# A change to a kernel

A Trainium2 kernel in raw Bass. Each change is traced through the code before it is run; then its result is given, and at the end why.

## The inputs

From the reference program:

~~~python
kernel_name = 'mk_decoder_postln_d1_seqx_r2_d1cd95'
~~~

The reference program's inputs, by name, type and shape:

~~~text
x: float32 [4, 1024, 512]
ctx_1024: float32 [4, 1024, 512]
L0_attn_wq: float32 [512, 1024]
L0_attn_wk: float32 [512, 1024]
L0_attn_wv: float32 [512, 1024]
L0_attn_wo: float32 [1024, 512]
L0_attn_rel_emb: float32 [32, 16]
L0_xattn_Wq: float32 [512, 512]
L0_xattn_bq: float32 [512]
L0_xattn_Wk: float32 [512, 512]
L0_xattn_bk: float32 [512]
L0_xattn_Wv: float32 [512, 512]
L0_xattn_bv: float32 [512]
L0_xattn_Er: float32 [1024, 32]
L0_ffn_Wg: float32 [512, 16]
L0_ffn_bg: float32 [16]
L0_ffn_w1: float32 [16, 512, 512]
L0_ffn_b1: float32 [16, 1]
L0_ffn_w2: float32 [16, 512, 512]
L0_ffn_b2: float32 [16, 1]
L0_ffn_w3: float32 [16, 512, 512]
L0_ffn_b3: float32 [16, 1]
~~~

## The kernel

This version passes the check below. Parts that the changes do not touch are left out, as marked.

~~~python
from contextlib import ExitStack
import numpy as np
import concourse.bass as bass
from concourse import mybir
F32 = mybir.dt.float32
F32R = mybir.dt.float32r
U32 = mybir.dt.uint32
ALU = mybir.AluOpType
ACT = mybir.ActivationFunctionType
AX = mybir.AxisListType
P = 128
S, D = 1024, 512
DC = D // P
ST = S // P
HALF = 512
HEADS = 16
DKV = 64
PAIRS = HEADS // 2
INNER = HEADS * DKV
IC = INNER // P
BUCKETS = 32
LINE = 2 * S
TOEP = 2 * S - P
DH = 32
QUADS = HEADS * DH // P
HPQ = P // DH
VW = DH + 2
LEAD = 6
XSCALE = float(DH) ** -0.5
E, TOPK = 16, 128
EPS = 1e-5
BIG = 3.0e38
EXTRA = 2
WXN = 3 * DC * P + EXTRA
def decoder_layer(nc, x, xT, cT, wqkv, wo, rel, onehot, wx, bv, erT, wg, bg, w1, b1, w2, b2, w3, b3,
                  row_base, ident_in, out):
    B = x.shape[0]
    ROWS = B * E
    with ExitStack() as ctx:
        def dram(name, shape):
            return nc.dram_tensor(name, shape, F32, kind="Internal").ap()
        lines_d = dram("lines_d", [HEADS, LINE])
        rows_d = dram("rows_d", [HEADS, P, LINE])
        skew_d = dram("skew_d", [HPQ * ST, P * S])
        x2_d = dram("x2_d", [B * S, D])
        y_d = dram("y_d", [B * S, D])
        logit_d = dram("logit_d", [B, E, S])
        def sem(name):
            return ctx.enter_context(nc.semaphore(name))
        psum = ctx.enter_context(nc.psum_tensor("psum", [P, 8, HALF], F32))
        SLOT = [psum[:, 0:2, :].rearrange("p a n -> p (a n)"), psum[:, 2:4, :].rearrange("p a n -> p (a n)")]
        PT = [psum[:, 4, :], psum[:, 5, :]]
        OB = [psum[:, 6, :], psum[:, 7, :]]
# ... lines 54 to 73 left out
        scores_ready = sem("scores_ready")
        rel_ready = sem("rel_ready")
        pt_for_act = sem("pt_for_act")
        pt_for_dve = sem("pt_for_dve")
        o_ready = sem("o_ready")
# ... lines 79 to 86 left out
        evac_by_act = sem("evac_by_act")
        evac_by_dve = sem("evac_by_dve")
        y_added = sem("y_added")
        probs_ready = sem("probs_ready")
        pt_by_act = sem("pt_by_act")
        pt_by_dve = sem("pt_by_dve")
        o_free = sem("o_free")
        norm_ready = sem("norm_ready")
        logits_copied = sem("logits_copied")
        max_ready = sem("max_ready")
        var_ready = sem("var_ready")
        root_ready = sem("root_ready")
        rel_copied = sem("rel_copied")
        rel_buf_free = sem("rel_buf_free")
        rel_stored = [sem(f"rel_stored{i}") for i in range(4)]
        skew_loaded = [sem(f"skew_loaded{i}") for i in range(4)]
        skew_free = sem("skew_free")
        masked = sem("masked")
# ... lines 105 to 107 left out
        dve_self = sem("dve_self")
        def sbp(name, shape, dt=F32):
            return ctx.enter_context(nc.sbuf_tensor(name, shape, dt))
# ... lines 111 to 124 left out
        def sb(name, shape, dt=F32):
            return attn.enter_context(nc.sbuf_tensor(name, shape, dt))
# ... lines 127 to 136 left out
        stack = sb("stack", [P, 2 * HPQ, S], F32R)
        vt = sb("vt", [P, ST, 2, P])
        vx = sb("vx", [P, ST, HPQ, VW])
        sc = [sb(f"sc{i}", [P, S]) for i in range(3)]
        nmax = sb("nmax", [P, 4])
        pts = [sb(f"pts{i}", [P, ST, HALF]) for i in range(2)]
        ptx = [pts[i][:, 0:2, :].rearrange("p a n -> p (a n)") for i in range(2)]
        rs = sb("rs", [P, HALF])
        big = sb("big", [P, IC, S])
        relb = [big[:, i, :] for i in range(4)]
        skw = [big[:, 4 + i, :] for i in range(4)]
        er_stack = sb("er_stack", [P, S], F32R)
        bv_sb = sb("bv_sb", [P, D])
        rx = sb("rx", [P, 2])
# ... lines 151 to 154 left out
        HI, LO = (slice(0, DKV), slice(DKV, P)), (slice(DKV, P), slice(0, DKV))
# ... lines 156 to 161 left out
        block = attn.enter_context(nc.Block())
        def width(t):
            return P * (t + 1)
        CONSTS = [(ident[:, :], ident_in), (wg_sb[:, :, :], wg.rearrange("(c p) e -> p c e", p=P)),
                  (bg_sb[:, :], bg.rearrange("(e a) -> e a", a=1)),
                  (bias1[:, :], b1.rearrange("e a -> a e").to_broadcast([P, E])),
                  (bias2[:, :], b2.rearrange("e a -> a e").to_broadcast([P, E])),
# ... lines 169 to 172 left out
        NCONST = 16 * len(CONSTS)
        @block.sync
        def _(sp):
# ... lines 176 to 188 left out
            with sp.Fori(0, B) as b:
# ... lines 190 to 198 left out
                with sp.Fori(0, PAIRS) as hp:
# ... lines 200 to 204 left out
                    for i in range(2):
# ... lines 206 to 208 left out
                        skewed = base[:, P - 1:P - 1 + P * (LINE - 1)].rearrange("a (p n) -> (a p) n", n=LINE - 1)
                        sp.dma_start(table[i][:, :], skewed[:, 0:TOEP]).then_inc(table_loaded[i], 16)
                sp.wait_ge(ct_free, 1)
                sp.sem_inc(ct_free, -1)
                sp.dma_start(ct, cT[bass.ds(b, 1), :, :].rearrange("a p n -> (a p) n")
                             .rearrange("p (c n) -> p c n", c=DC)).then_inc(ct_loaded, 16)
                with sp.Fori(0, QUADS) as qd:
# ... lines 216 to 226 left out
                                             part[DH * h:DH * h + DH, :].bitcast(F32)
                                             ).then_inc(stacked[h], 16)
                    LAG = 3
                    for i in range(HPQ * ST + LAG):
                        if i < HPQ * ST:
                            w = width(i % ST)
                            sp.wait_ge(rel_copied, i + 1)
                            sp.dma_start(skew_d[i, 0:P * w].rearrange("(p n) -> p n", n=w),
                                         relb[i % 4][:, 0:w]).then_inc(rel_stored[i % 4], 16)
                        j = i - LAG
                        if j >= 0:
                            w = width(j % ST)
                            sp.wait_ge(rel_stored[j % 4], 16 * (j // 4 + 1))
                            sp.sem_inc(rel_buf_free, 1)
                            sp.wait_ge(skew_free, j + 1)
                            skewed = skew_d[j, P - 1:P - 1 + P * (w - 1)].rearrange("(p n) -> p n", n=w - 1)
                            src = bass.AP(tensor=skewed.tensor, offset=skewed.offset, ap=[[w - 1, P], [1, w]])
                            sp.dma_start(skw[j % 4][:, 0:w], src).then_inc(skew_loaded[j % 4], 16)
                    sp.sem_inc(rel_copied, -HPQ * ST)
                    sp.sem_inc(skew_free, -HPQ * ST)
                    for i in range(4):
                        sp.sem_inc(rel_stored[i], -16 * (HPQ * ST // 4))
                sp.wait_ge(x2_ready, 1)
                sp.sem_inc(x2_ready, -1)
                for dst in (x2_d, y_d):
# ... lines 252 to 260 left out
        def _(pool):
            pool.memset(vt[:, :, 0, DKV:P], 1.0)
            pool.memset(vt[:, :, 1, 0:DKV], 1.0)
            pool.memset(vx[:, :, :, DH:VW], 1.0).then_inc(ones_set, 1)
            with pool.Fori(0, B) as b:
                with pool.Fori(0, QUADS) as qd:
                    for i in range(HPQ * ST):
                        t = i % ST
                        pool.wait_ge(skew_loaded[i % 4], 16 * (i // 4 + 1))
                        last = skw[i % 4][:, P * t:P * t + P]
                        pool.affine_select(out=last, in_=last, compare_op=ALU.is_ge, fill=-BIG, base=0,
                                           pattern=[[-1, P]], channel_multiplier=1).then_inc(masked, 1)
                    for i in range(4):
                        pool.sem_inc(skew_loaded[i], -16 * (HPQ * ST // 4))
        @block.scalar
        def _(act):
            def exp_tile(k, buf, n):
                act.wait_ge(max_ready, k + 1)
                act.activation(sc[buf][:, 0:n], sc[buf][:, 0:n], ACT.Exp, bias=nmax[:, buf:buf + 1],
                               scale=-1.0).then_inc(probs_ready, 1)
            def root_of_variance():
                act.wait_ge(var_ready, 1)
                act.sem_inc(var_ready, -1)
                act.activation(root[:, :], veps[:, :], ACT.Sqrt).then_inc(root_ready, 1)
            def even_transposes():
                for t in range(0, ST, 2):
                    act.wait_ge(pt_for_act, t // 2 + 1)
                    act.copy(xt[:, :, P * t:P * t + P], PT[0].rearrange("p (c n) -> p c n", c=DC)
                             ).then_inc(pt_by_act, 1)
                act.sem_inc(pt_for_act, -(ST // 2))
            act.wait_ge(line_made, 1)
            act.copy(line_sb, psum[0:HEADS, 0:4, :]).then_inc(line_copied, 1)
            act.sem_inc(rel_buf_free, 4)
            act.wait_ge(const_loaded, NCONST)
            with act.Fori(0, B):
                with act.Fori(0, PAIRS):
# ... lines 297 to 307 left out
                    for h in range(2):
                        ins = act.copy(vt[:, 0:4, h, DKV * h:DKV * h + DKV],
                                       PT[0].rearrange("p (t h d) -> p t h d", t=4, h=2)[:, :, h, :])
                    ins.then_inc(evac_by_act, 1)
                    for k in range(2 * ST + 2):
                        if k >= 2:
                            j = k - 2
                            t = j % 4
                            act.wait_ge(pt_for_act, j + 1)
                            act.copy(pts[j // 4 % 2][:, 0:4, P * t:P * t + P],
                                     PT[0].rearrange("p (c n) -> p c n", c=4)).then_inc(pt_by_act, 1)
                        if k < 2 * ST:
                            exp_tile(k, k % 3, S)
# ... lines 321 to 324 left out
                with act.Fori(0, QUADS):
                    for n, hi in enumerate((q_hi, k_hi)):
                        act.wait_ge(proj_for_act, n + 1)
                        act.activation(hi, SLOT[n], ACT.Identity, bias=wx_sb[:, WXN - 2 + n:WXN - 1 + n]
                                       ).then_inc(hi_ready, 1)
                    act.sem_inc(proj_for_act, -2)
                    def copy_rel(i):
                        w = width(i % ST)
                        act.wait_ge(rel_ready, i + 1)
                        act.wait_ge(rel_buf_free, i + 1)
                        act.copy(relb[i % 4][:, 0:w], SLOT[0][:, 0:w]).then_inc(evac_by_act, 1)
                    for i in range(LEAD):
                        copy_rel(i)
                    for i in range(HPQ * ST):
                        if i + LEAD < HPQ * ST:
                            copy_rel(i + LEAD)
                        exp_tile(i, i % 3, width(i % ST))
                    act.sem_inc(max_ready, -HPQ * ST)
                    act.sem_inc(rel_ready, -HPQ * ST)
                    act.sem_inc(rel_buf_free, -HPQ * ST)
                root_of_variance()
                even_transposes()
        @block.vector
        def _(dve):
            def done(ins):
                ins.then_inc(dve_self, 1)
                dve.wait_ge(dve_self, 1)
                dve.sem_inc(dve_self, -1)
            def normalize_rows():
                for t in range(ST):
                    ins = dve.bn_aggr(mv[:, t, :], stats[:, t, :])
                done(ins)
                dve.tensor_scalar(veps[:, :], mv[:, :, 1], EPS, None, ALU.add).then_inc(var_ready, 1)
                dve.wait_ge(root_ready, 1)
                dve.sem_inc(root_ready, -1)
# ... lines 360 to 364 left out
                for t in range(ST):
                    dve.tensor_scalar(xr[:, t, :], xr[:, t, :], mv[:, t, 0:1], rstd[:, t:t + 1],
                                      ALU.subtract, ALU.mult).then_inc(norm_ready, 1)
            def odd_transposes():
                for t in range(1, ST, 2):
                    dve.wait_ge(pt_for_dve, t // 2 + 1)
                    dve.tensor_copy(xt[:, :, P * t:P * t + P], PT[1].rearrange("p (c n) -> p c n", c=DC)
                                    ).then_inc(pt_by_dve, 1)
                dve.sem_inc(pt_for_dve, -(ST // 2))
            dve.wait_ge(ones_set, 1)
# ... lines 375 to 378 left out
            with dve.Fori(0, B):
                with dve.Fori(0, PAIRS) as hp:
                    dve.wait_ge(hi_ready, 1)
                    for h in range(2):
                        ins = dve.tensor_tensor(q_st[h][LO[h], :], SLOT[0][HI[h], :],
                                                q_st[h][HI[h], :].bitcast(F32), ALU.subtract)
                    ins.then_inc(evac_by_dve, 1)
                    dve.wait_ge(hi_ready, 2)
                    dve.sem_inc(hi_ready, -2)
# ... lines 388 to 398 left out
                    for k in range(2 * ST + 3):
# ... lines 400 to 415 left out
                        if k >= 6 and (k - 6) % 4 == 0:
# ... lines 417 to 419 left out
                            o = OB[g % 2]
                            dve.wait_ge(o_ready, g + 1)
                            done(dve.reciprocal(rs[v0:v0 + DKV, :], o[s0:s0 + DKV, :]))
                            if g % 2 == 1:
                                dve.sem_inc(table_free[h], 1)
                            dst = big[v0:v0 + DKV, bass.ds(hp, 1), HALF * (g % 2):HALF * (g % 2) + HALF]
                            dve.tensor_tensor(dst.rearrange("p a n -> p (a n)"), o[v0:v0 + DKV, :],
                                              rs[v0:v0 + DKV, :], ALU.mult).then_inc(o_free, 1)
                    dve.sem_inc(scores_ready, -2 * ST)
                    dve.sem_inc(pt_for_dve, -2 * ST)
# ... lines 430 to 441 left out
                with dve.Fori(0, QUADS) as qd:
# ... lines 443 to 449 left out
                    for n in range(2):
                        dve.wait_ge(proj_for_dve, 1 + n)
                        for t in range(4):
                            ins = dve.tensor_tensor(
                                vx[:, 4 * n + t, :, 0:DH],
                                PT[n][:, P * t:P * t + P].rearrange("p (h d) -> p h d", h=HPQ),
                                bv_sb[:, bass.ds(qd * P, P)].rearrange("p (h d) -> p h d", h=HPQ), ALU.add)
                        ins.then_inc(evac_by_dve, 1)
                    dve.sem_inc(proj_for_dve, -2)
                    for i in range(HPQ * ST + 2):
                        if i < HPQ * ST:
                            w = width(i % ST)
                            dve.wait_ge(scores_ready, i + 1)
                            dve.wait_ge(masked, i + 1)
                            dve.tensor_tensor_reduce(sc[i % 3][:, 0:w], SLOT[1][:, 0:w], skw[i % 4][:, 0:w], -XSCALE,
                                                     BIG, ALU.add, ALU.min, nmax[:, i % 3:i % 3 + 1]
                                                     ).then_inc(max_ready, 1)
                        if 1 <= i < HPQ * ST + 1:
                            j = i - 1
                            w = width(j % ST)
                            dve.wait_ge(pt_for_dve, j + 1)
                            dve.tensor_copy(ptx[j % 2][:, 0:w], psum[:, 4:6, :].rearrange("p a n -> p (a n)")[:, 0:w]
                                            ).then_inc(pt_by_dve, 1)
                        if i >= 2:
                            j = i - 2
                            h, t = j // ST, j % ST
                            o = OB[j % 2]
                            dve.wait_ge(o_ready, j + 1)
                            done(dve.reciprocal(rx[:, j % 2:j % 2 + 1], o[:, DH:DH + 1]))
                            if i < HPQ * ST:
                                dve.sem_inc(skew_free, 1)
                            cols = xr[:, t, bass.ds(qd * P + DH * h, DH)]
                            dve.scalar_tensor_tensor(out=cols, in0=o[:, 0:DH], scalar=rx[:, j % 2:j % 2 + 1], in1=cols,
                                                     op0=ALU.mult, op1=ALU.add).then_inc(o_free, 1)
                    done(dve.drain())
                    dve.sem_inc(skew_free, 2)
                    dve.sem_inc(scores_ready, -HPQ * ST)
                    dve.sem_inc(masked, -HPQ * ST)
                    dve.sem_inc(pt_for_dve, -HPQ * ST)
                    dve.sem_inc(o_ready, -HPQ * ST)
                for t in range(ST):
                    ins = dve.bn_stats(stats[:, t, :], xr[:, t, :])
                done(ins)
# ... lines 493 to 505 left out
        def _(pe):
            def transpose_rows():
                for t in range(ST):
                    pe.wait_ge(norm_ready, t + 1)
                    if t >= 2:
                        pe.wait_ge(pt_by_dve if t % 2 else pt_by_act, t // 2)
                    for c in range(DC):
                        mm = pe.transpose(PT[t % 2][:, P * c:P * c + P], xr[:, t, P * c:P * c + P], ident[:, :])
                    mm.then_inc(pt_for_dve if t % 2 else pt_for_act, 1)
                pe.wait_ge(pt_by_act, ST // 2)
                pe.wait_ge(pt_by_dve, ST // 2)
                pe.sem_inc(pt_by_act, -(ST // 2))
                pe.sem_inc(pt_by_dve, -(ST // 2))
                pe.sem_inc(norm_ready, -ST)
# ... lines 520 to 526 left out
            with pe.Fori(0, B):
                pe.wait_ge(xt_loaded, 16)
                pe.sem_inc(xt_loaded, -16)
                with pe.Fori(0, PAIRS):
# ... lines 531 to 545 left out
                    for k in range(2 * ST + 3):
# ... lines 547 to 567 left out
                        if 2 <= k < 2 * ST + 2:
                            j = k - 2
                            if j == 0:
                                pe.wait_ge(evac_by_act, 1)
                                pe.sem_inc(evac_by_act, -1)
                                pe.wait_ge(evac_by_dve, 3)
                                pe.sem_inc(evac_by_dve, -3)
                                pe.sem_inc(w_free, 1)
                            pe.wait_ge(probs_ready, j + 1)
                            for half in range(2):
                                if j >= 1:
                                    pe.wait_ge(pt_by_dve if half else pt_by_act, j)
                                for c in range(4):
                                    col = P * (4 * half + c)
                                    mm = pe.transpose(PT[half][:, P * c:P * c + P], sc[j % 3][:, col:col + P],
                                                      ident[:, :])
                                mm.then_inc(pt_for_dve if half else pt_for_act, 1)
                    pe.sem_inc(probs_ready, -2 * ST)
                    pe.sem_inc(pt_by_act, -2 * ST)
                    pe.sem_inc(pt_by_dve, -2 * ST)
                    pe.sem_inc(o_free, -4)
                pe.wait_ge(o_free, 2)
                pe.wait_ge(wo_loaded, 16)
                pe.sem_inc(wo_loaded, -16)
# ... lines 592 to 604 left out
                with pe.Fori(0, QUADS):
                    def project(a, src):
                        for n in range(2):
                            for c in range(DC):
                                mm = pe.matmul(psum[:, 2 * a + n, :], wxw[:, a, c, :],
                                               src[:, c, HALF * n:HALF * n + HALF], start=(c == 0), stop=(c == DC - 1))
                        return mm
                    def relative(i):
                        h, t = i // ST, i % ST
                        w = width(t)
                        if t == 0:
                            pe.wait_ge(q_stacked[h], 64)
                            pe.sem_inc(q_stacked[h], -64)
                        if i >= 1:
                            pe.wait_ge(evac_by_act, i)
                            pe.sem_inc(rel_copied, 1)
                        for n in range(0, w, HALF):
                            m = min(HALF, w - n)
                            mm = pe.matmul(SLOT[0][:, n:n + m], stack[:, h, P * t:P * t + P],
                                           er_stack[:, S - w + n:S - w + n + m], start=True, stop=True)
                        mm.then_inc(rel_ready, 1)
                    pe.wait_ge(wx_loaded, 16)
                    pe.sem_inc(wx_loaded, -16)
                    project(0, xt).then_inc(proj_for_act, 1)
# ... lines 629 to 633 left out
                                mm = pe.matmul(PT[n][:, P * t:P * t + P], ct[:, c, tok:tok + P],
                                               wxw[:, 2, c, :], start=(c == 0), stop=(c == DC - 1))
                        mm.then_inc(proj_for_dve, 1)
                    pe.wait_ge(evac_by_dve, 1)
                    for i in range(LEAD):
                        relative(i)
                    for i in range(HPQ * ST + 2):
                        if i + LEAD < HPQ * ST:
                            relative(i + LEAD)
                        if i + LEAD == HPQ * ST:
                            pe.wait_ge(evac_by_act, HPQ * ST)
                            pe.sem_inc(evac_by_act, -HPQ * ST)
                            pe.sem_inc(rel_copied, 1)
                        if i < HPQ * ST:
                            h, t = i // ST, i % ST
                            w = width(t)
                            if i == 0:
                                pe.wait_ge(evac_by_dve, 4)
                                pe.sem_inc(evac_by_dve, -4)
                                pe.sem_inc(wx_free, 1)
                                pe.sem_inc(wo_free, 1)
                            elif i == 1:
                                pe.wait_ge(probs_ready, 1)
                            else:
                                pe.wait_ge(pt_by_dve, i - 1)
                            if t == 0:
                                pe.wait_ge(k_stacked[h], 64)
                                pe.sem_inc(k_stacked[h], -64)
                            for n in range(0, w, HALF):
                                m = min(HALF, w - n)
                                mm = pe.matmul(SLOT[1][:, n:n + m], stack[:, h, P * t:P * t + P],
                                               stack[:, HPQ + h, n:n + m], start=True, stop=True)
                            mm.then_inc(scores_ready, 1)
                        if i >= 2:
                            j = i - 2
                            pe.wait_ge(pt_by_dve, j + 1)
                            pe.wait_ge(o_free, j + 1)
                            t = j % ST
                            for c in range(t + 1):
                                mm = pe.matmul(OB[j % 2][:, 0:VW], ptx[j % 2][:, P * c:P * c + P],
                                               vx[:, c, j // ST, :], start=(c == 0), stop=(c == t))
                            mm.then_inc(o_ready, 1)
                        if 1 <= i < HPQ * ST + 1:
                            j = i - 1
                            pe.wait_ge(probs_ready, j + 1)
                            if j >= 1:
                                pe.wait_ge(pt_by_dve, j)
                            for c in range(j % ST + 1):
                                mm = pe.transpose(PT[c // 4][:, P * (c % 4):P * (c % 4) + P],
                                                  sc[j % 3][:, P * c:P * c + P], ident[:, :])
                            mm.then_inc(pt_for_dve, 1)
                    pe.sem_inc(probs_ready, -HPQ * ST)
                    pe.sem_inc(pt_by_dve, -HPQ * ST)
                    pe.sem_inc(o_free, -HPQ * ST)
                transpose_rows()
                pe.wait_ge(o_free, 2)
                for n in range(2):
                    for c in range(DC):
# ... lines 692 to 699 left out
        def sf(name, shape, dt=F32):
            return ffn.enter_context(nc.sbuf_tensor(name, shape, dt))
# ... lines 702 to 724 left out
        BANK = [psum[:, i, :] for i in range(8)]
# ... lines 726 to 748 left out
        def store_rows(sp, b):
            sp.wait_ge(fin_ready, b + 1)
            sp.dma_start(out[b].rearrange("(t p) d -> p t d", p=P), fin[b % 2][:, :, :]
                         ).then_inc(fin_stored[b % 2], 16)
        @block2.sync
        def _(sp):
            sp.dma_start(pr[:, :], logit_d.rearrange("b e n -> (b e) n")).then_inc(lg_loaded, 16)
            for n in range(2):
                sp.sem_inc(we_free[n], 1)
            with sp.Fori(0, E) as e:
                for n, w in enumerate((w1, w2, w3)):
                    sp.wait_ge(we_free[n], 1)
                    sp.sem_inc(we_free[n], -1)
                    sp.dma_start(w_e[n][:, :, :], w[bass.ds(e, 1), :, :].rearrange("a (c p) n -> p (a c) n", p=P)
                                 ).then_inc(we_loaded[n], 16)
            sp.wait_ge(experts_done, 1)
            for b in range(B):
                if b >= 2:
                    sp.wait_ge(fin_stored[b % 2], 16 * (b // 2))
                sp.dma_start(fin[b % 2][:, :, :], y_d[b * S:b * S + S, :].rearrange("(t p) d -> p t d", p=P)
                             ).then_inc(fin_loaded[b % 2], 16)
                if b >= 1:
                    store_rows(sp, b - 1)
            store_rows(sp, B - 1)
            for i in range(min(2, B)):
                sp.wait_ge(fin_stored[i], 16 * ((B + 1 - i) // 2))
        @block2.gpsimd
        def _(pool):
            def gather(e):
                pool.tensor_copy(idx_g[:, :], rows[:, :, bass.ds(e, 1)].rearrange("p b a -> p (b a)")
                                 ).then_inc(idx_copied, 1)
                pool.wait_ge(idx_copied, 1)
                pool.sem_inc(idx_copied, -1)
                for b in range(B):
                    pool.indirect_dma_start(tok[:, b, :], None, x2_d,
                                            bass.IndirectOffsetOnAxis(ap=idx_g[:, b:b + 1], axis=0)
                                            ).then_inc(gathered[b], 16)
            pool.wait_ge(picks_done, 1)
            gather(0)
            pool.sem_inc(oute_free, 1)
            with pool.Fori(0, E) as e:
                pool.wait_ge(tok_free, 1)
                pool.sem_inc(tok_free, -1)
                pool.tensor_copy(idx_s[:, :], idx_g[:, :]).then_inc(idx_copied, 1)
                pool.wait_ge(idx_copied, 1)
                pool.sem_inc(idx_copied, -1)
                gather(e + 1)
                pool.wait_ge(oute_ready, 1)
                pool.sem_inc(oute_ready, -1)
                for b in range(B):
                    pool.indirect_dma_start(y_d, bass.IndirectOffsetOnAxis(ap=idx_s[:, b:b + 1], axis=0),
                                            oute[:, b, :], None, compute_op=ALU.add).then_inc(scattered[b], 16)
                for b in range(B):
                    pool.wait_ge(scattered[b], 16 * (e + 1))
                pool.sem_inc(oute_free, 1)
            for b in range(B):
                pool.wait_ge(gathered[b], 16 * (E + 1))
            pool.sem_inc(experts_done, 1)
        @block2.scalar
        def _(act):
            act.wait_ge(row_max_ready, 1)
            act.activation(pr[:, :], pr[:, :], ACT.Exp, bias=rmax[:, :], accum_out=rsum[:, :]
                           ).then_inc(row_exp_ready, 1)
            for b in range(B):
                act.wait_ge(fin_var, b + 1)
                act.activation(froot[:, b % 2, :], fve[:, b % 2, :], ACT.Sqrt).then_inc(fin_root, 1)
        @block2.vector
        def _(dve):
            def done(ins):
                ins.then_inc(dve_self, 1)
                dve.wait_ge(dve_self, 1)
                dve.sem_inc(dve_self, -1)
# ... lines 821 to 841 left out
            NT = B * P
# ... lines 843 to 884 left out
        def _(pe):
            pe.wait_ge(picked, 1)
            pe.transpose(BANK[0][:, 0:ROWS], row_no[:, :], ident[0:ROWS, 0:ROWS])
            pe.transpose(BANK[1][:, 0:ROWS], top[:, :], ident[0:ROWS, 0:ROWS]).then_inc(picks_turned, 1)
            NT = B * P
            with pe.Fori(0, E) as e:
                for b in range(B):
                    pe.wait_ge(gathered[b], 16 * (e + 1))
                for c in range(DC):
                    pe.wait_ge(bank_empty, c + 1)
                    for b in range(B):
                        mm = pe.transpose(BANK[c][:, P * b:P * b + P], tok[:, b, P * c:P * c + P], ident[:, :])
                    mm.then_inc(bank_full, 1)
                for layer in range(2):
                    src = (tokT, hid[0])[layer]
                    for o in range(DC):
                        pe.wait_ge(bank_empty, DC * (layer + 1) + o + 1)
                        if o == 0:
                            pe.wait_ge(bank_empty, 8 + DC * (layer + 1))
                            pe.wait_ge(we_loaded[layer], 16)
                            pe.sem_inc(we_loaded[layer], -16)
                            pe.sem_inc((tok_free, we_free[0])[layer], 1)
                        for c in range(DC):
                            mm = pe.matmul(BANK[4 * (1 - layer) + o][:, 0:NT], w_e[layer][:, c, P * o:P * o + P],
                                           src[:, c, :], start=(c == 0), stop=(c == DC - 1))
                        mm.then_inc(bank_full, 1)
                    if layer == 0:
                        pe.sem_inc(we_free[2], 1)
                pe.wait_ge(bank_empty, 8 + 3 * DC)
                pe.sem_inc(we_free[1], 1)
                pe.wait_ge(we_loaded[2], 16)
                pe.sem_inc(we_loaded[2], -16)
                for b in range(B):
                    for c in range(DC):
                        mm = pe.matmul(BANK[4 + b], hid[1][:, c, P * b:P * b + P], w_e[2][:, c, :],
                                       start=(c == 0), stop=(c == DC - 1))
                    mm.then_inc(bank_full, 1)
                pe.sem_inc(bank_empty, -(3 * DC + B))
        ffn.close()
_BUCKETS, _FAR = 32, 128
def _bucket_of_distance():
    rel = np.arange(-(S - 1), S + 1)
    n, half = np.abs(rel), _BUCKETS // 2
    exact = half // 2
    far = exact + (np.log(np.maximum(n, 1).astype(np.float32) / np.float32(exact))
                   / np.float32(np.log(_FAR / exact)) * np.float32(half - exact)).astype(np.int32)
    bucket = (rel > 0) * half + np.where(n < exact, n, np.minimum(far, half - 1))
    return (np.arange(_BUCKETS)[:, None] == bucket[None, :]).astype(np.float32)
def kernel(**inputs):
# ... lines 934 to 937 left out
    def columns(t):
        return t.reshape(nb, S, DC, P).transpose(0, 3, 2, 1).reshape(nb, P, DC * S)
    def chunks(w, groups):
        return w.reshape(DC, P, groups, P).transpose(2, 1, 0, 3)
# ... lines 942 to 953 left out
    for name, v in arrays.items():
        v = np.ascontiguousarray(v)
        feeds[f"{name}_dram"] = v
        aps[name] = nc.dram_tensor(f"{name}_dram", v.shape, mybir.dt.from_np(v.dtype), kind="ExternalInput").ap()
    out = nc.dram_tensor("out_dram", (nb, S, D), F32, kind="ExternalOutput").ap()
# ... lines 959 to 962 left out
~~~

## The check

Each version is built for the chip and then run in the instruction-level simulator with its race detector on. The run must end, and the outputs must be finite and agree with the reference within bounds. A version can fail by a data race, a semaphore race, a deadlock, NaN or inf, wrong values, a read of memory that it has not written, or a refusal by the build. The simulator fills memory that was never written with NaN and refuses most reads of bytes that still belong to an earlier tile. The race detector takes semaphore waits and drains, with what follows from them, as order. Queue order serves between TensorE's matmuls and transposes, except in the row-tile case below; on another engine it does not order a compute instruction's write after an earlier compute instruction's read, whatever the distance. It also counts as data races, when nothing orders them, two engines on one PSUM bank and 32-partition quadrant, reads included; two matmuls from different row tiles of one tiling mode into one bank and quadrant; and two Pool instructions in which different Q7 cores both read or both write the same 16 partitions, the cores being counted from each operand's start partition. A wait on an engine's compute instruction covers its earlier compute instructions. Most reads of SBUF or PSUM bytes last written under another tensor's name are refused, padding included.

## Change 1, to the kernel above

~~~diff
--- before.py
+++ after.py
@@ -25,7 +25,8 @@
 QUADS = HEADS * DH // P
 HPQ = P // DH
 VW = DH + 2
-LEAD = 6
+XT = HPQ * ST
+LEAD = 7
 XSCALE = float(DH) ** -0.5
 E, TOPK = 16, 128
 EPS = 1e-5
@@ -41,7 +42,7 @@
             return nc.dram_tensor(name, shape, F32, kind="Internal").ap()
         lines_d = dram("lines_d", [HEADS, LINE])
         rows_d = dram("rows_d", [HEADS, P, LINE])
-        skew_d = dram("skew_d", [HPQ * ST, P * S])
+        skew_d = dram("skew_d", [XT, P * S])
         x2_d = dram("x2_d", [B * S, D])
         y_d = dram("y_d", [B * S, D])
         logit_d = dram("logit_d", [B, E, S])
@@ -162,6 +163,10 @@
         block = attn.enter_context(nc.Block())
         def width(t):
             return P * (t + 1)
+        def wide_before(i):
+            return (ST - 4) * (i // ST) + max(0, i % ST - 4)
+        OX = [psum[:, 6, P * i:P * i + VW] for i in range(4)]
+        REL = OB[1]
         CONSTS = [(ident[:, :], ident_in), (wg_sb[:, :, :], wg.rearrange("(c p) e -> p c e", p=P)),
                   (bg_sb[:, :], bg.rearrange("(e a) -> e a", a=1)),
                   (bias1[:, :], b1.rearrange("e a -> a e").to_broadcast([P, E])),
@@ -227,8 +232,8 @@
                                              part[DH * h:DH * h + DH, :].bitcast(F32)
                                              ).then_inc(stacked[h], 16)
                     LAG = 3
-                    for i in range(HPQ * ST + LAG):
-                        if i < HPQ * ST:
+                    for i in range(XT + LAG):
+                        if i < XT:
                             w = width(i % ST)
                             sp.wait_ge(rel_copied, i + 1)
                             sp.dma_start(skew_d[i, 0:P * w].rearrange("(p n) -> p n", n=w),
@@ -242,10 +247,10 @@
                             skewed = skew_d[j, P - 1:P - 1 + P * (w - 1)].rearrange("(p n) -> p n", n=w - 1)
                             src = bass.AP(tensor=skewed.tensor, offset=skewed.offset, ap=[[w - 1, P], [1, w]])
                             sp.dma_start(skw[j % 4][:, 0:w], src).then_inc(skew_loaded[j % 4], 16)
-                    sp.sem_inc(rel_copied, -HPQ * ST)
-                    sp.sem_inc(skew_free, -HPQ * ST)
+                    sp.sem_inc(rel_copied, -XT)
+                    sp.sem_inc(skew_free, -XT)
                     for i in range(4):
-                        sp.sem_inc(rel_stored[i], -16 * (HPQ * ST // 4))
+                        sp.sem_inc(rel_stored[i], -16 * (XT // 4))
                 sp.wait_ge(x2_ready, 1)
                 sp.sem_inc(x2_ready, -1)
                 for dst in (x2_d, y_d):
@@ -264,18 +269,20 @@
             pool.memset(vx[:, :, :, DH:VW], 1.0).then_inc(ones_set, 1)
             with pool.Fori(0, B) as b:
                 with pool.Fori(0, QUADS) as qd:
-                    for i in range(HPQ * ST):
+                    for i in range(XT):
                         t = i % ST
                         pool.wait_ge(skew_loaded[i % 4], 16 * (i // 4 + 1))
                         last = skw[i % 4][:, P * t:P * t + P]
                         pool.affine_select(out=last, in_=last, compare_op=ALU.is_ge, fill=-BIG, base=0,
                                            pattern=[[-1, P]], channel_multiplier=1).then_inc(masked, 1)
                     for i in range(4):
-                        pool.sem_inc(skew_loaded[i], -16 * (HPQ * ST // 4))
+                        pool.sem_inc(skew_loaded[i], -16 * (XT // 4))
         @block.scalar
         def _(act):
-            def exp_tile(k, buf, n):
+            def exp_tile(k, buf, n, skewed=False):
                 act.wait_ge(max_ready, k + 1)
+                if skewed:
+                    act.sem_inc(skew_free, 1)
                 act.activation(sc[buf][:, 0:n], sc[buf][:, 0:n], ACT.Exp, bias=nmax[:, buf:buf + 1],
                                scale=-1.0).then_inc(probs_ready, 1)
             def root_of_variance():
@@ -328,20 +335,31 @@
                         act.activation(hi, SLOT[n], ACT.Identity, bias=wx_sb[:, WXN - 2 + n:WXN - 1 + n]
                                        ).then_inc(hi_ready, 1)
                     act.sem_inc(proj_for_act, -2)
-                    def copy_rel(i):
-                        w = width(i % ST)
-                        act.wait_ge(rel_ready, i + 1)
-                        act.wait_ge(rel_buf_free, i + 1)
-                        act.copy(relb[i % 4][:, 0:w], SLOT[0][:, 0:w]).then_inc(evac_by_act, 1)
+                    def copy_rel(i, n):
+                        m = min(HALF, width(i % ST) - n)
+                        if i >= XT or m <= 0:
+                            return
+                        act.wait_ge(rel_ready, i + wide_before(i) + n // HALF + 1)
+                        if n == 0:
+                            act.wait_ge(rel_buf_free, i + 1)
+                        act.copy(relb[i % 4][:, n:n + m], REL[:, 0:m]).then_inc(evac_by_act, 1)
                     for i in range(LEAD):
-                        copy_rel(i)
-                    for i in range(HPQ * ST):
-                        if i + LEAD < HPQ * ST:
-                            copy_rel(i + LEAD)
-                        exp_tile(i, i % 3, width(i % ST))
-                    act.sem_inc(max_ready, -HPQ * ST)
-                    act.sem_inc(rel_ready, -HPQ * ST)
-                    act.sem_inc(rel_buf_free, -HPQ * ST)
+                        copy_rel(i, 0)
+                        copy_rel(i, HALF)
+                    for i in range(XT + 2):
+                        copy_rel(i + LEAD, 0)
+                        copy_rel(i + LEAD, HALF)
+                        j = i - 2
+                        if j >= 0 and j % ST >= 4:
+                            w = width(j % ST)
+                            act.wait_ge(pt_for_act, wide_before(j) + 1)
+                            act.copy(ptx[j % 2][:, HALF:w], PT[1][:, 0:w - HALF]).then_inc(pt_by_act, 1)
+                        if i < XT:
+                            exp_tile(i, i % 3, width(i % ST), skewed=True)
+                    act.sem_inc(max_ready, -XT)
+                    act.sem_inc(pt_for_act, -wide_before(XT))
+                    act.sem_inc(rel_ready, -(XT + wide_before(XT)))
+                    act.sem_inc(rel_buf_free, -XT)
                 root_of_variance()
                 even_transposes()
         @block.vector
@@ -456,37 +474,35 @@
                                 bv_sb[:, bass.ds(qd * P, P)].rearrange("p (h d) -> p h d", h=HPQ), ALU.add)
                         ins.then_inc(evac_by_dve, 1)
                     dve.sem_inc(proj_for_dve, -2)
-                    for i in range(HPQ * ST + 2):
-                        if i < HPQ * ST:
+                    for i in range(XT + 4):
+                        if i < XT:
                             w = width(i % ST)
                             dve.wait_ge(scores_ready, i + 1)
                             dve.wait_ge(masked, i + 1)
-                            dve.tensor_tensor_reduce(sc[i % 3][:, 0:w], SLOT[1][:, 0:w], skw[i % 4][:, 0:w], -XSCALE,
-                                                     BIG, ALU.add, ALU.min, nmax[:, i % 3:i % 3 + 1]
+                            dve.tensor_tensor_reduce(sc[i % 3][:, 0:w], SLOT[i % 2][:, 0:w], skw[i % 4][:, 0:w],
+                                                     -XSCALE, BIG, ALU.add, ALU.min, nmax[:, i % 3:i % 3 + 1]
                                                      ).then_inc(max_ready, 1)
-                        if 1 <= i < HPQ * ST + 1:
-                            j = i - 1
-                            w = width(j % ST)
+                        if i >= 4:
+                            dve.wait_ge(o_ready, i - 3)
+                            dve.reciprocal(rx[:, i % 2:i % 2 + 1], OX[i % 4][:, DH:DH + 1]).then_inc(dve_self, 1)
+                        if 2 <= i < XT + 2:
+                            j = i - 2
+                            w = min(HALF, width(j % ST))
                             dve.wait_ge(pt_for_dve, j + 1)
-                            dve.tensor_copy(ptx[j % 2][:, 0:w], psum[:, 4:6, :].rearrange("p a n -> p (a n)")[:, 0:w]
-                                            ).then_inc(pt_by_dve, 1)
-                        if i >= 2:
-                            j = i - 2
+                            dve.tensor_copy(ptx[j % 2][:, 0:w], PT[0][:, 0:w]).then_inc(pt_by_dve, 1)
+                        if i >= 4:
+                            j = i - 4
                             h, t = j // ST, j % ST
-                            o = OB[j % 2]
-                            dve.wait_ge(o_ready, j + 1)
-                            done(dve.reciprocal(rx[:, j % 2:j % 2 + 1], o[:, DH:DH + 1]))
-                            if i < HPQ * ST:
-                                dve.sem_inc(skew_free, 1)
+                            dve.wait_ge(dve_self, 1)
+                            dve.sem_inc(dve_self, -1)
                             cols = xr[:, t, bass.ds(qd * P + DH * h, DH)]
-                            dve.scalar_tensor_tensor(out=cols, in0=o[:, 0:DH], scalar=rx[:, j % 2:j % 2 + 1], in1=cols,
-                                                     op0=ALU.mult, op1=ALU.add).then_inc(o_free, 1)
+                            dve.scalar_tensor_tensor(out=cols, in0=OX[i % 4][:, 0:DH], scalar=rx[:, i % 2:i % 2 + 1],
+                                                     in1=cols, op0=ALU.mult, op1=ALU.add).then_inc(o_free, 1)
                     done(dve.drain())
-                    dve.sem_inc(skew_free, 2)
-                    dve.sem_inc(scores_ready, -HPQ * ST)
-                    dve.sem_inc(masked, -HPQ * ST)
-                    dve.sem_inc(pt_for_dve, -HPQ * ST)
-                    dve.sem_inc(o_ready, -HPQ * ST)
+                    dve.sem_inc(scores_ready, -XT)
+                    dve.sem_inc(masked, -XT)
+                    dve.sem_inc(pt_for_dve, -XT)
+                    dve.sem_inc(o_ready, -XT)
                 for t in range(ST):
                     ins = dve.bn_stats(stats[:, t, :], xr[:, t, :])
                 done(ins)
@@ -609,20 +625,21 @@
                                 mm = pe.matmul(psum[:, 2 * a + n, :], wxw[:, a, c, :],
                                                src[:, c, HALF * n:HALF * n + HALF], start=(c == 0), stop=(c == DC - 1))
                         return mm
-                    def relative(i):
+                    def relative(i, n):
+                        if i >= XT or n >= width(i % ST):
+                            return
                         h, t = i // ST, i % ST
-                        w = width(t)
+                        w, chunk = width(t), i + wide_before(i) + n // HALF
                         if t == 0:
                             pe.wait_ge(q_stacked[h], 64)
                             pe.sem_inc(q_stacked[h], -64)
-                        if i >= 1:
-                            pe.wait_ge(evac_by_act, i)
+                        if chunk >= 1:
+                            pe.wait_ge(evac_by_act, chunk)
+                        if i >= 1 and n == 0:
                             pe.sem_inc(rel_copied, 1)
-                        for n in range(0, w, HALF):
-                            m = min(HALF, w - n)
-                            mm = pe.matmul(SLOT[0][:, n:n + m], stack[:, h, P * t:P * t + P],
-                                           er_stack[:, S - w + n:S - w + n + m], start=True, stop=True)
-                        mm.then_inc(rel_ready, 1)
+                        m = min(HALF, w - n)
+                        pe.matmul(REL[:, 0:m], stack[:, h, P * t:P * t + P], er_stack[:, S - w + n:S - w + n + m],
+                                  start=True, stop=True).then_inc(rel_ready, 1)
                     pe.wait_ge(wx_loaded, 16)
                     pe.sem_inc(wx_loaded, -16)
                     project(0, xt).then_inc(proj_for_act, 1)
@@ -634,17 +651,16 @@
                                 mm = pe.matmul(PT[n][:, P * t:P * t + P], ct[:, c, tok:tok + P],
                                                wxw[:, 2, c, :], start=(c == 0), stop=(c == DC - 1))
                         mm.then_inc(proj_for_dve, 1)
-                    pe.wait_ge(evac_by_dve, 1)
                     for i in range(LEAD):
-                        relative(i)
-                    for i in range(HPQ * ST + 2):
-                        if i + LEAD < HPQ * ST:
-                            relative(i + LEAD)
-                        if i + LEAD == HPQ * ST:
-                            pe.wait_ge(evac_by_act, HPQ * ST)
-                            pe.sem_inc(evac_by_act, -HPQ * ST)
+                        relative(i, 0)
+                        relative(i, HALF)
+                    for i in range(XT + 3):
+                        relative(i + LEAD, 0)
+                        if i + LEAD == XT:
+                            pe.wait_ge(evac_by_act, XT + wide_before(XT))
+                            pe.sem_inc(evac_by_act, -(XT + wide_before(XT)))
                             pe.sem_inc(rel_copied, 1)
-                        if i < HPQ * ST:
+                        if i < XT:
                             h, t = i // ST, i % ST
                             w = width(t)
                             if i == 0:
@@ -652,39 +668,49 @@
                                 pe.sem_inc(evac_by_dve, -4)
                                 pe.sem_inc(wx_free, 1)
                                 pe.sem_inc(wo_free, 1)
-                            elif i == 1:
-                                pe.wait_ge(probs_ready, 1)
-                            else:
-                                pe.wait_ge(pt_by_dve, i - 1)
+                            if 2 <= i < 4:
+                                pe.wait_ge(probs_ready, i - 1)
                             if t == 0:
                                 pe.wait_ge(k_stacked[h], 64)
                                 pe.sem_inc(k_stacked[h], -64)
                             for n in range(0, w, HALF):
                                 m = min(HALF, w - n)
-                                mm = pe.matmul(SLOT[1][:, n:n + m], stack[:, h, P * t:P * t + P],
+                                mm = pe.matmul(SLOT[i % 2][:, n:n + m], stack[:, h, P * t:P * t + P],
                                                stack[:, HPQ + h, n:n + m], start=True, stop=True)
                             mm.then_inc(scores_ready, 1)
-                        if i >= 2:
-                            j = i - 2
+                        relative(i + LEAD, HALF)
+                        if i >= 3:
+                            j = i - 3
+                            t = j % ST
                             pe.wait_ge(pt_by_dve, j + 1)
-                            pe.wait_ge(o_free, j + 1)
-                            t = j % ST
+                            if t >= 4:
+                                pe.wait_ge(pt_by_act, wide_before(j) + 1)
+                            if j >= 2:
+                                pe.wait_ge(o_free, j - 1)
                             for c in range(t + 1):
-                                mm = pe.matmul(OB[j % 2][:, 0:VW], ptx[j % 2][:, P * c:P * c + P],
+                                mm = pe.matmul(OX[j % 4], ptx[j % 2][:, P * c:P * c + P],
                                                vx[:, c, j // ST, :], start=(c == 0), stop=(c == t))
                             mm.then_inc(o_ready, 1)
-                        if 1 <= i < HPQ * ST + 1:
-                            j = i - 1
+                        if 2 <= i < XT + 2:
+                            j = i - 2
+                            t = j % ST
                             pe.wait_ge(probs_ready, j + 1)
                             if j >= 1:
                                 pe.wait_ge(pt_by_dve, j)
-                            for c in range(j % ST + 1):
+                            for c in range(t + 1):
+                                if c == 4 and wide_before(j) >= 1:
+                                    pe.wait_ge(pt_by_act, wide_before(j))
                                 mm = pe.transpose(PT[c // 4][:, P * (c % 4):P * (c % 4) + P],
                                                   sc[j % 3][:, P * c:P * c + P], ident[:, :])
-                            mm.then_inc(pt_for_dve, 1)
-                    pe.sem_inc(probs_ready, -HPQ * ST)
-                    pe.sem_inc(pt_by_dve, -HPQ * ST)
-                    pe.sem_inc(o_free, -HPQ * ST)
+                                if c == min(t, 3):
+                                    mm.then_inc(pt_for_dve, 1)
+                            if t >= 4:
+                                mm.then_inc(pt_for_act, 1)
+                    pe.sem_inc(probs_ready, -XT)
+                    pe.sem_inc(pt_by_dve, -XT)
+                    pe.sem_inc(pt_by_act, -wide_before(XT))
+                    pe.wait_ge(o_free, XT)
+                    pe.sem_inc(o_free, -XT)
                 transpose_rows()
                 pe.wait_ge(o_free, 2)
                 for n in range(2):
~~~

### Trace

1. The diff in order.
 - Constants: `XT = HPQ * ST` = 4*8 = 32; `LEAD` 6 to 7; `skew_d` keeps its shape.
 - `wide_before`, `OX` (four [P, 34] views of PSUM bank 6 at columns 0, 128, 256, 384) and `REL` = `OB[1]` (bank 7) are new.
 - sp and pool: only `XT` for the product.
 - `exp_tile` takes `skewed` and then increments `skew_free`.
 - act QUADS loop: `copy_rel(i, n)` copies one 512-column chunk from `REL`; act copies the wide part of `ptx` from `PT[1]`; `pt_for_act`, `pt_by_act`, `rel_ready` totals change.
 - dve loop: `XT + 4` trips, scores from `SLOT[i % 2]`, reciprocal moved ahead of the `ptx` copy, outputs read from `OX`; its `skew_free` increments go.
 - pe: `relative(i, n)` in chunks, `evac_by_dve` 1 wait removed, scores alternate slots, outputs go to `OX[j % 4]` at lag 3, transposes at lag 2 split between two semaphores, `o_free` wait becomes `j - 1`.

2. Names and counts. `wide_before(4)` = 0, `wide_before(5)` = 1, `wide_before(8)` = 4, `wide_before(32)` = 16. Wide tiles are t = 4..7, four per head, so the count is right. Chunks number 32 + 16 = 48; `rel_ready` is cleared by 48 on act and `evac_by_act` by 48 on pe. `pt_for_act` and `pt_by_act` are cleared by 16. All agree with the increments. `OX[3]` ends at column 384 + 34 = 418, under 512.

3. Does the relative pipeline lock up with LEAD 7 and four `relb` buffers? Act prelude tile 4 waits `rel_buf_free` 5, the initial 4 plus one from sp at j = 0. That sp trip is i = 3 and needs `rel_copied` 4, which pe gives in `relative(4, 0)` after `evac_by_act` 4; act has copied tiles 0..3. Tile 6 needs sp j = 2, `rel_copied` 6, given by `relative(6, 0)`. In the main loop at act trip i, tile i+7 needs sp j = i+3, which has passed the `skew_free` wait of j = i+2, value i+3. Act has by then added i increments; the starting credit of `skew_free` is in omitted lines, but the old code consumed `j + 1` with four buffers and returned 32 per quad, which needs 4. So 4 + i ≥ i + 3 holds. For `relative(i + 7, HALF)` pe waits for act's copy of chunk (i+7, 0) in act trip i, behind exp i-1, whose scores pe already issued. The loop moves.

4. Are `SLOT[i % 2]` scores safe? Pe trip i writes the slot that `tensor_tensor_reduce` i-2 read. For i = 2, 3 `pe.wait_ge(probs_ready, i - 1)` covers it through exp. For i ≥ 4, pe trip i-1 did the output of j = i-4 after `pt_by_dve` ≥ i-3. That is dve's copy in dve trip i-2, which stands after reduce i-2 on the same engine, and a wait covers earlier instructions. Closed. At i = 0 the `evac_by_dve` 4 wait precedes the first scores, and the removed wait on 1 guarded `SLOT[0]`, which `relative` no longer writes.

5. Buffers `sc` and `skw`. Reduce i overwrites `sc[i % 3]` after `scores_ready` i+1; pe issued transposes of tile i-3 in trip i-1, earlier on its queue, so they are covered. `skew_free` now rises after `max_ready` i+1, that is, after the reduce that read `skw[i % 4]`. Closed.

6. `PT` banks. Transpose j into `PT[0]` waits `pt_by_dve` j; into `PT[1]` waits `pt_by_act` `wide_before(j)`, all earlier wide copies. In the loop over tiles dve reads only bank 4 and act only bank 5, and the increments stand on the last transpose of each half. There these banks keep one engine pair each, ordered both ways.

7. `REL`, bank 7: each chunk waits `evac_by_act` for the previous copy, and each copy waits `rel_ready`. Only pe and act touch it inside the loop. Before the first quad the `o_free` 2 wait follows the last pair's reads; the wo part between is left out and is not judged.

8. Bank 6 now holds all four outputs. Can pe write one `OX` while dve reads another? The two engines:
 - pe trip i: `pe.wait_ge(pt_by_dve, j + 1)`, j = i-3; `if j >= 2: pe.wait_ge(o_free, j - 1)`; matmuls into `OX[j % 4]`.
 - dve trip i: reduce i; `dve.wait_ge(o_ready, i - 3)`; `dve.reciprocal(rx[...], OX[i % 4][:, DH:DH + 1])`, reading output i-4.

 Run i = 4. Dve waits `o_ready` 1, given by output 0 in pe trip 3, and reads `OX[0]`. Pe trip 4 writes output 1 into `OX[1]`, with no `o_free` wait since j = 1, after `pt_by_dve` 2. That increment is dve's copy in dve trip 3, before the reciprocal of trip 4. So pe may be writing bank 6 while dve reads bank 6, all partitions.

9. Does another edge order that pair? Dve side: reduce 4 waits scores 4, issued in pe trip 4 before output 1, so it does not place the read after the write; `o_ready` 1 does not include output 1. The `pt_for_dve` 3 wait does come after output 1, but stands after the reciprocal. Pe side: `relative(11, HALF)` waits act's copies of act trip 4, which lie behind exp 3, hence reduce 3, not reciprocal 4. Nothing orders the pair.

10. A middle trip, i = 20: pe writes output 17 after `pt_by_dve` 18 (dve trip 19) and `o_free` 16. Dve trip 20 reads output 16 once `o_ready` is 17. Even without counting a starting credit on `o_free`, 16 means only outputs 0..15 are freed. The credit of 2 implied by the old `j + 1` wait with two banks makes it looser. `scalar_tensor_tensor` of trip 20, reading output 16, is likewise not held ahead of output 18 in pe trip 21: that one needs `pt_by_dve` 19, the copy before it in dve trip 20. The distinct columns do not help: the Trainium skill, on PSUM, states that TensorE writing while VectorE reads one bank and quadrant collides whatever the address, and the check counts it so.

11. `rx[i % 2]` and `dve_self`: the reciprocal increments, the wait of 1 precedes the reader, and the clear follows; no `done` falls between. Closed.

12. Forecast: no lock-up and no unwritten read appears; the fault is bank 6, unordered between pe's output matmuls and dve's reciprocal on nearly every trip from i = 4. It should be reported as a data race, a PSUM bank conflict.

Verdict before the run: it fails with a data race (chance of passing: 5 in 100).

### Result

The version failed with a data race.

~~~text
PsumBankConflict: PSUM bank conflict (core 0): DVE READ(psum) and the earlier PE WRITE(psum) both use PSUM bank 6, partitions 0-31, and nothing orders them: the earlier instruction is PE instruction #2352 and engine DVE is only synchronized with PE instructions through #2350.
Prior Instruction I-2453 :  PE Matmult out=[dt.float32@psum_set+3200:[[4096, 128], [1, 34]]] in=[dt.float32@vx_set+136:[[1088, 128], [1, 34]], dt.float32@pts1_set+128:[[4096, 128], [1, 128]]] start_tensor_calc=False stop_tensor_calc=True tile_size=(128, 128) tile_position=(0, 0)  update:S[o_ready]++1
Current Instruction I-1265 : DVE Reciprocal wait:S[o_ready]>=1 out=[dt.float32@rx_set:[[2, 128], [1, 1]]] in=[dt.float32@psum_set+3104:[[4096, 128], [1, 1]]]  update:S[dve_self]++1
~~~

## Trying a fix

Steps 8 to 10 found it: PE #2352 writes `OX[1]` (psum_set+3200), the DVE reciprocal reads `OX[0]` (+3104), and DVE knows PE only through #2350. Each output must await the preceding `o_free`; transposes must then precede outputs, or that wait deadlocks.

~~~diff
--- before.py
+++ after.py
@@ -680,16 +680,4 @@
                             mm.then_inc(scores_ready, 1)
                         relative(i + LEAD, HALF)
-                        if i >= 3:
-                            j = i - 3
-                            t = j % ST
-                            pe.wait_ge(pt_by_dve, j + 1)
-                            if t >= 4:
-                                pe.wait_ge(pt_by_act, wide_before(j) + 1)
-                            if j >= 2:
-                                pe.wait_ge(o_free, j - 1)
-                            for c in range(t + 1):
-                                mm = pe.matmul(OX[j % 4], ptx[j % 2][:, P * c:P * c + P],
-                                               vx[:, c, j // ST, :], start=(c == 0), stop=(c == t))
-                            mm.then_inc(o_ready, 1)
                         if 2 <= i < XT + 2:
                             j = i - 2
@@ -707,4 +695,15 @@
                             if t >= 4:
                                 mm.then_inc(pt_for_act, 1)
+                        if i >= 3:
+                            j = i - 3
+                            t = j % ST
+                            pe.wait_ge(pt_by_dve, j + 1)
+                            if t >= 4:
+                                pe.wait_ge(pt_by_act, wide_before(j) + 1)
+                            pe.wait_ge(o_free, j + 2)
+                            for c in range(t + 1):
+                                mm = pe.matmul(OX[j % 4], ptx[j % 2][:, P * c:P * c + P],
+                                               vx[:, c, j // ST, :], start=(c == 0), stop=(c == t))
+                            mm.then_inc(o_ready, 1)
                     pe.sem_inc(probs_ready, -XT)
                     pe.sem_inc(pt_by_dve, -XT)
~~~

With the standing credit of 2, `o_free` at `j + 2` means outputs 0 to j-1 have been read, and `o_ready` orders each read after its write. In trip i the transposes of i-2 now release DVE's copy, which precedes the freeing of output i-4, so no cycle forms. The `ptx` and score-slot orders survive. The remaining risk is the credit, likely seeded in a left-out line, or a second fault hidden by the first. Chance of passing: 84 in 100.

The patched version passed the check.

The run confirms that `o_free` `j + 2` closes the bank 6 race without deadlock, and bears out the credit of 2, whose seeding is in left-out lines; it was not run on a chip. The patch cures the fault but gives up overlapping an output with the previous one's reads. "transposes must then precede outputs" holds for dve's present order only: dve could instead free an output before its `ptx` copy. `pe.wait_ge(o_free, XT)` is now redundant, after 33.

## Why change 1 failed

The deciding rule is the Trainium skill's PSUM page: TensorE and VectorE collide per bank and quadrant, whatever the columns. Before the change `OB[j % 2]` put consecutive outputs in banks 6 and 7, and `o_free` `j + 1`, with the credit of 2, held each write behind the reads of output j-2 in the same bank. On a chip the overlap raises an error and can return wrong data, so the harm is real.

The trace in hindsight. The forecast was right, by the real cause. One statement in step 9 is false: "`relative(11, HALF)` waits act's copies of act trip 4". Tile 11 has t = 3 and width 512, so that call returns at once. The wait is in `relative(11, 0)`, for `evac_by_act` 15; its last chunk, tile 10's only one, is copied in act trip 3, behind exp 2 and reduce 2. The conclusion stands. Step 10's credit of 2 rests on left-out lines, but the patched version bears it out: with less, its first output would lock, and with more the race would remain. Steps 3 and 7 lean on unseen lines for the `skew_free` credit and bank 7's earlier use; the patched version keeps both designs and passes.

To carry over. When output buffers are multiplied by slicing one PSUM bank by columns, check that each TensorE write into that bank is ordered, before or after, against every VectorE or ScalarE access to the other slices in the same quadrants too, counting any starting credit in the semaphore.
